# A change to a kernel

A Trainium2 kernel in raw Bass. Each change is traced through the code before it is run; then its result is given, and at the end why.

## The inputs

From the reference program:

~~~python
kernel_name = 'mk_conv_attn_hybrid_d2_conv_nchw512_r2_014330'
~~~

The reference program's inputs, by name, type and shape:

~~~text
x: float32 [8, 256, 32, 32]
L0_conv_gamma: float32 [1, 256, 1, 1]
L0_conv_w_qkv: float32 [768, 256]
L0_conv_w_out: float32 [256, 256]
L0_conv_cpb_w0: float32 [64, 2]
L0_conv_cpb_b0: float32 [64]
L0_conv_cpb_w1: float32 [64, 64]
L0_conv_cpb_b1: float32 [64]
L0_conv_cpb_w2: float32 [8, 64]
L0_conv_cpb_b2: float32 [8]
L1_attn_W: float32 [256, 768]
L1_attn_b: float32 [768]
L1_ffn_gate_weight: float32 [1, 256, 8]
L1_ffn_experts: float32 [8, 256, 256]
~~~

## The kernel

This version passes the check below. Parts that the changes do not touch are left out, as marked.

~~~python
import concourse.bass as bass
from concourse import mybir
from contextlib import ExitStack
def build(nc, x, gamma, wqkv, wout, w1q, b1cols, b1v, gatew, experts, relt, cw0, cb0, cw1, cb1, cw2, cb2,
          ident, rot, etab, out):
    F32, F16, U32 = mybir.dt.float32, mybir.dt.float16, mybir.dt.uint32
    ALU = mybir.AluOpType
    ACT = mybir.ActivationFunctionType
    AX = mybir.AxisListType
    B, C, N = x.shape
    P = 128
    KT = C // P
    NT = N // P
    H, D = 8, C // 8
# ... lines 15 to 20 left out
    E = gatew.shape[1]
    M = N // E
    WS = 64.0
    W1S = 16.0
    QS = float(D) ** -0.5
    CH = 512
    NC = N // CH
# ... lines 28 to 33 left out
    KTU = NT
# ... lines 35 to 37 left out
    edram = nc.dram_tensor("rel_embedding_halves", [2 * D, N], F16).ap()
    qk_dram = [nc.dram_tensor(f"query_key_halves_{i}", [B, G, (4, 6)[i], P, N], F16).ap() for i in range(2)]
    v_dram = [nc.dram_tensor(f"values_{i}", [B, P, NT, C], F32).ap() for i in range(2)]
    row_dram = [nc.dram_tensor(f"token_rows_{i}", [B // 2 * N, C + 1], F32).ap() for i in range(2)]
    o_dram = nc.dram_tensor("attended_halves", [B, P, 2, KT, N], F16).ap()
    x1_dram = nc.dram_tensor("tokens_after_first", [B, P, KT, N], F32).ap()
    t_dram = nc.dram_tensor("tokens_after_attention", [B, P, KT, N], F32).ap()
    ctx = ExitStack()
    with ctx:
        def sb(name, shape, dt):
            return ctx.enter_context(nc.sbuf_tensor(name, shape, dt))
        def sem(name):
            return ctx.enter_context(nc.semaphore(name))
# ... lines 51 to 54 left out
        gates = sb("gates", [P, B * NT * E], F32)
        idf = sb("idf", [P, P], F32)
# ... lines 57 to 63 left out
        PS = ctx.enter_context(nc.psum_tensor("PS", [P, 8, CH], F32))
# ... lines 65 to 73 left out
        with ExitStack() as es:
            def ssem(name):
                return es.enter_context(nc.semaphore(name))
            w_sum = KT * (3 * C + C + 4 * C)
            flat = es.enter_context(nc.sbuf_tensor("set_scratch", [P, 6 * N], F32))
# ... lines 79 to 83 left out
            mirrored = bass.AP(flat, SIDE * SIDE - 1, [[6 * N, H], [-1, SIDE * SIDE]])
            m_high = zf[0:H, 0:SIDE * SIDE].bitcast(F16)[:, 0:SIDE * SIDE]
            m_low = zf[0:H, 0:SIDE * SIDE].bitcast(F16)[:, SIDE * SIDE:2 * SIDE * SIDE]
            e_f = flat[0:D, 4 * N:5 * N]
            e_p = flat[0:D, 5 * N:6 * N].bitcast(F16).rearrange("p (s n) -> p s n", s=2)
# ... lines 89 to 113 left out
            def _(sp):
# ... lines 115 to 117 left out
                sp.dma_start(idf[:], ident).then_inc(cst_in, 16)
# ... lines 119 to 135 left out
                for n in range(BP):
                    sp.dma_start(bass.AP(wdram.tensor, n * HR * W, [[W, HR], [H * SIDE * W, W], [1, W]]),
                                 bass.AP(tdram.tensor, n * HR * SIDE + W - 1, [[SIDE, HR], [-1, W], [1, W]])
# ... lines 139 to 143 left out
            def centre_weights(pe, j):
# ... lines 145 to 152 left out
                for k_ in range(KT):
                    last = nc.tensor.matmul(PS[:, 4 + j % 4, 0:cols.stop - cols.start], cen[:, int(k_ != k), :], st[:, k_, cols],
# ... lines 155 to 157 left out
            def _(pe):
                pe.wait_ge(net_in, 7 * 16)
                for layer, (w_, src, rows) in enumerate(((c_w0, rel, 64), (c_w1, h0, 64), (c_w2, h1, H))):
                    for c in range(NR):
# ... lines 162 to 166 left out
                        nc.tensor.matmul(PS[0:rows, n % 4, 0:RC], w_, src[:, c * RC:(c + 1) * RC],
# ... lines 168 to 171 left out
            def _(act):
                for layer, (dst, b_, rows) in enumerate(((h0, c_b0, 64), (h1, c_b1, 64), (tab, c_b2, H))):
                    for c in range(NR):
                        n = layer * NR + c
                        act.wait_ge(net_mm, n + 1)
                        nc.scalar.activation(dst[:, c * RC:(c + 1) * RC], PS[0:rows, n % 4, 0:RC], ACT.Identity,
                                             bias=b_).then_inc(net_act, 1)
                        j = n - NR
                        if 0 <= j < len(WJ):
                            wd, _, k, cols, scale, _ = WJ[j]
                            act.wait_ge(w_mid, j + 1)
                            nc.scalar.activation(wd[:, 0, k, cols], PS[:, 4 + j % 4, 0:cols.stop - cols.start], ACT.Copy,
# ... lines 184 to 192 left out
                for odd in range(2):
                    for s in range(2):
                        rows = H // 2 * SIDE
                        act.dma_start(turned_bias[(2 * odd + s) * W:(2 * odd + s + 1) * W, :, :].rearrange("p h z -> p (h z)").rearrange(
                            "p (r w) -> p r w", w=W),
                            bass.AP(mdram.tensor, (2 * s + odd) * rows * SIDE, [[1, W], [SIDE, rows], [1, W]])
                            ).then_inc(mir_in, 16)
            @block.gpsimd
            def _(pool):
# ... lines 202 to 206 left out
                nc.gpsimd.tensor_tensor(cen[:, 0, :], idf[:], cen[:, 1, :], ALU.add).then_inc(centring, 1)
            @block.vector
            def _(dve):
                for layer, dst in enumerate((h0, h1)):
                    for c in range(NR):
# ... lines 212 to 214 left out
                        nc.vector.scalar_tensor_tensor(out=v, in0=v, scalar=0.1, in1=v, op0=ALU.mult,
                                                       op1=ALU.max).then_inc(net_dve, 1)
                        if n == NR - 1:
                            dve.wait_ge(g_in, 16)
                            dve.wait_ge(w_in, 16 * len(WL))
                            for k in range(KT):
                                nc.vector.tensor_scalar(WL[0][2][:, k, :], WL[0][2][:, k, :], gam[:, k:k + 1], None,
                                                        ALU.mult).then_inc(g_scaled, 1)
                        j = n - NR
                        if 0 <= j < len(WJ):
                            wd, _, k, cols, scale, _ = WJ[j]
                            dve.wait_ge(w_high, j + 1)
                            nc.vector.scalar_tensor_tensor(
                                out=wd[:, 1, k, cols], in0=PS[:, 4 + j % 4, 0:cols.stop - cols.start], scalar=scale,
                                in1=wd[:, 0, k, cols], op0=ALU.mult, op1=ALU.subtract).then_inc(w_low, 1)
                dve.wait_ge(mir_high, 1)
                nc.vector.tensor_tensor(m_low, mirrored, m_high, ALU.subtract).then_inc(mir_low, 1)
                dve.wait_ge(w_high, len(WJ) + 1)
                nc.vector.scalar_tensor_tensor(out=wout_p[:, 1], in0=WL[1][2], scalar=WS, in1=wout_p[:, 0], op0=ALU.mult,
                                               op1=ALU.subtract)
                dve.wait_ge(e_high, 1)
                nc.vector.scalar_tensor_tensor(out=e_p[:, 1, :], in0=e_f, scalar=W1S, in1=e_p[:, 0, :], op0=ALU.mult,
                                               op1=ALU.subtract).then_inc(e_low, 1)
                dve.wait_ge(cst_in, 48)
                with nc.allow_low_precision(reason="each sum has a single one among zeros"):
                    nc.vector.reduce_sum(eyes[:], bass.AP(idf, W - 1, [[P, P], [-1, W], [W, ROWS]]), AX.X)
                nc.vector.tensor_scalar(bcol[:, 0:4], bcol[:, 0:4], -QS * W1S, None, ALU.mult)
                nc.vector.tensor_scalar(bcol[:, 4:6], bcol[:, 4:6], W1S, None, ALU.mult)
# ... lines 243 to 245 left out
        def batch(dram, b):
            return dram[bass.ds(b, 1)]
        TT = CH // P
        NCH = B * NC
        def token_phase(kind):
            with ExitStack() as es:
                def ssem(name):
                    return es.enter_context(nc.semaphore(f"{name}_{kind}"))
                def tile(name, shape, dt):
                    return es.enter_context(nc.sbuf_tensor(f"{name}_{kind}", shape, dt))
# ... lines 256 to 261 left out
                XR, OR = 4, 3
# ... lines 263 to 272 left out
                if kind == 1:
                    oin = tile("oin", [P, OR, 2, KT, CH], F16)
                    rots = tile("rots", [P, 2, N], F32)
                    tf = tile("tf", [P, 2, 2, CH], F32)
                    rf = tile("rf", [P, 2, CH], F32)
                sems = [ssem(n) for n in ("full", "res", "bn", "agg", "std", "rstd_ok", "scaled", "high", "low", "q_high",
                                          "q_low", "turned", "added", "r_high", "r_low", "vals", "rot_in", "bias_in")]
                (full, res, bn, agg, std, rstd_ok, scaled, high, low, q_high, q_low, turned, added, r_high, r_low, vals,
# ... lines 281 to 303 left out
                def read_out(name):
# ... lines 305 to 311 left out
                    return {"proj": (res, KT * u + m + 1), "tp": (bn, TT * u + 2 * (m + 1)), "bc": (scaled, u + 1),
                            "v": (vals, NV * u + m + 1)}[what]
                def bank(name):
                    return PS[:, at[name] % 8, :]
# ... lines 316 to 319 left out
                with nc.Block() as block:
                    @block.sync
                    def _(sp):
# ... lines 323 to 334 left out
                        def store(u):
# ... lines 336 to 343 left out
                            sp.wait_ge(vals, NV * (u + 1))
                            sp.dma_start(v_dram[kind][b, :, (u % NC) * TT:(u % NC + 1) * TT], vst[:, u % 2]
                                         ).then_inc(v_stored[u % 2], 16)
                        ahead = OR if kind == 1 else XR
                        for u in range(ahead):
# ... lines 349 to 351 left out
                        for u in range(-2, NCH):
# ... lines 353 to 361 left out
                            if u + 2 + ahead - 1 >= ahead and u + 1 + ahead < NCH:
                                load(u + 1 + ahead)
# ... lines 364 to 372 left out
                    def _(pe):
# ... lines 374 to 389 left out
                        for name in order:
# ... lines 391 to 398 left out
                            elif what == "tp":
# ... lines 400 to 403 left out
                                for t in range(2):
                                    for k in range(KT):
                                        tok = slice((2 * m + t) * P, (2 * m + t + 1) * P)
                                        last = nc.tensor.transpose(ps[:, t * C + k * P:t * C + (k + 1) * P],
                                                                   xin[:, u % XR, k, tok], idf[:])
                            elif what == "bc":
                                pe.wait_ge(rstd_ok, u + 1)
                                for t in range(TT):
                                    last = nc.tensor.matmul(ps[:, t * P:(t + 1) * P], rs[:, u % 2, t:t + 1].broadcast_to([P, P]),
                                                            idf[:], start=True, stop=True)
# ... lines 414 to 425 left out
                    def _(act):
# ... lines 427 to 439 left out
                        for name in order:
# ... lines 441 to 458 left out
                            elif what == "v" and kind == 0:
# ... lines 460 to 462 left out
                                nc.scalar.activation(vst[:, u % 2, 2 * m:2 * m + 2, :].rearrange("p t c -> p (t c)"),
                                                     bank(name), ACT.Copy, scale=1.0 / SC).then_inc(vals, 1)
# ... lines 465 to 469 left out
                    def _(pool):
                        def split(c):
                            pool.wait_ge(high, c + 1)
                            nc.gpsimd.tensor_tensor(xl[:, c % 3], xn[:, c % 2], xh[:, c % 3], ALU.subtract).then_inc(low, 1)
                        def add(s):
# ... lines 475 to 477 left out
                            nc.gpsimd.tensor_tensor(rf[:, s % 2, :], tf[:, s % 2, 0, :], tf[:, s % 2, 1, :],
                                                    ALU.add).then_inc(added, 1)
                        def turned_low(u, g):
                            s = u * G + g
                            pool.wait_ge(r_high, s + 1)
                            nc.gpsimd.tensor_tensor(stg[:, u % 2, g, 3, :], rf[:, s % 2, :], stg[:, u % 2, g, 2, :],
                                                    ALU.subtract).then_inc(r_low, 1)
                        for name in order:
# ... lines 486 to 488 left out
                            if kind == 1 and what == "qk":
                                g, w = divmod(m, NQ // G)
                                if w == 1:
                                    add(u * G + g)
# ... lines 493 to 497 left out
                    def _(dve):
# ... lines 499 to 505 left out
                        for name in order:
# ... lines 507 to 510 left out
                            if what == "proj":
                                dve.wait_ge(full, n + 1)
                                dve.wait_ge(loaded[u % XR], 16 * (u // XR + 1))
                                nc.vector.scalar_tensor_tensor(out=xin[:, u % XR, m, :], in0=bank(name), scalar=1.0 / WS,
                                                               in1=xin[:, u % XR, m, :], op0=ALU.mult,
                                                               op1=ALU.add).then_inc(res, 1)
# ... lines 517 to 525 left out
                            elif what == "bc":
# ... lines 527 to 532 left out
                                nc.vector.tensor_tensor(xn[:, u % 2], xin[:, u % XR], bank(name).unsqueeze(1).broadcast_to(
                                    [P, KT, CH]), ALU.mult).then_inc(scaled, 1)
                            elif what == "qk":
# ... lines 536 to 538 left out
                                if kind == 0:
                                    dve.wait_ge(q_high, 2 * s + w + 1)
                                    nc.vector.scalar_tensor_tensor(out=lo, in0=bank(name), scalar=(QS, 1.0)[w] / SC, in1=hi,
                                                                   op0=ALU.mult, op1=ALU.subtract).then_inc(q_low, 1)
                                    continue
                                b_ = bcol[:, w * G + g:w * G + g + 1]
                                if w < 2:
# ... lines 546 to 549 left out
                                    if w == 1:
                                        nc.vector.scalar_tensor_tensor(out=tf[:, s % 2, 1, :], in0=bank(name), scalar=b_,
                                                                       in1=rots[:, 1, tok], op0=ALU.add,
                                                                       op1=ALU.mult).then_inc(turned, 1)
                                if w != 1:
                                    dve.wait_ge(q_high, 2 * s + w // 2 + 1)
                                    nc.vector.scalar_tensor_tensor(out=lo, in0=bank(name), scalar=b_, in1=hi, op0=ALU.add,
                                                                   op1=ALU.subtract).then_inc(q_low, 1)
                                if w == 0:
                                    nc.vector.scalar_tensor_tensor(out=tf[:, s % 2, 0, :], in0=bank(name), scalar=b_,
                                                                   in1=rots[:, 0, tok], op0=ALU.add,
                                                                   op1=ALU.mult).then_inc(turned, 1)
                            elif kind == 1:
# ... lines 563 to 565 left out
                                nc.vector.scalar_tensor_tensor(
                                    out=vst[:, u % 2, 2 * m:2 * m + 2, :], in0=bank(name).rearrange("p (t c) -> p t c", t=2),
                                    scalar=1.0 / SC, in1=bvb[:].unsqueeze(1).broadcast_to([P, 2, C]), op0=ALU.mult,
                                    op1=ALU.add).then_inc(vals, 1)
                reset(sems)
        def attention_first():
            with ExitStack() as es:
                def ssem(name):
                    return es.enter_context(nc.semaphore(f"{name}_af"))
                def tile(name, shape, dt):
                    return es.enter_context(nc.sbuf_tensor(f"{name}_af", shape, dt))
                LEAD = 3 * D
                KS = tile("KS", [P, 2, HG, N], F16)
                QS_ = tile("QS", [P, 2, HG, N], F16)
                KM = tile("KM", [P, 2, N], F16)
                QM = tile("QM", [P, 2, 2, N], F16)
                V = tile("V", [P, 2, NT, C // G], F32)
# ... lines 583 to 591 left out
                max_ps = [PS[:, 2 * i:2 * i + 2, :].rearrange("p a n -> p (a n)") for i in range(2)]
                score_ps = [PS[:, 4 + i, :] for i in range(3)]
                out_ps = PS[:, 7, :]
# ... lines 595 to 609 left out
                def load_group(sp, q, b, g):
                    src = batch(qk_dram[0], b)[:, g].rearrange("a s p n -> (a p) s n")
                    for s, plane in ((0, 2), (1, 0)):
                        into = KM[:, q % 2, 0:CH] if s == 0 else QM[:, q % 2, 0, :]
                        sp.dma_start(into, src[:, plane, 0:CH] if s == 0 else src[:, plane, :]).then_inc(stk[q % 2], 16)
                        for h in range(2):
                            rows, back = slice(h * P // 2, (h + 1) * P // 2), slice((1 - h) * P // 2, (2 - h) * P // 2)
                            into = KM[rows, q % 2, CH:N] if s == 0 else QM[rows, q % 2, 1, :]
                            sp.dma_start(into, src[back, plane, CH:N] if s == 0 else src[back, plane, :]).then_inc(stk[q % 2], 16)
# ... lines 619 to 634 left out
                def max_products(pe, n, u, ms):
                    g, first = queries(u)
                    if ms[0] == MH:
                        pe.wait_ge(max_read, n)
                        nc.tensor.transpose(max_ps[n % 2][0:HG * TT, 0:P], row_min[:], idf[:]).then_inc(max_full, 1)
# ... lines 640 to 651 left out
                def max_reduce(dve, n, u, m):
                    g, first = queries(u)
                    dve.wait_ge(max_full, n + 1)
                    if m < MH:
                        t, j = divmod(m, HG)
                        z = (ZU - W - ROWS * (first // P + t)) * W
                        nc.vector.tensor_tensor_reduce(
                            out=max_ps[n % 2], in0=max_ps[n % 2], in1=bias[:, g * HG + j, z:z + N], scale=-1.0, scalar=3.0e38,
                            op0=ALU.add, op1=ALU.min, accum_out=row_min[:, j * TT + t:j * TT + t + 1]).then_inc(max_read, 1)
# ... lines 661 to 716 left out
                with nc.Fori(0, B // NB) as i_:
                    with nc.Block() as block:
                        @block.sync
                        def _(sp):
# ... lines 721 to 726 left out
                            for u in range(NU):
                                q = u // NC
                                if u % NC == 0:
                                    if q >= 1:
                                        sp.wait_ge(full, u * SU)
                                    load_group(sp, q + 1, (b0 + (q + 1) // G) % B, (q + 1) % G)
                                    if q >= 1:
                                        sp.wait_ge(weighed, u * KTU)
                                    load_values(sp, q + 1, (b0 + (q + 1) // G) % B, (q + 1) % G)
# ... lines 736 to 834 left out
                        def _(pool):
                            def finish(u):
                                pool.wait_ge(taken, u + 1)
                                pool.wait_ge(max_read, job_at[(u, "den")] + 1)
                                nc.gpsimd.tensor_tensor(oS[:, u % 2], oS[:, u % 2], rec[:, u % 2, :], ALU.mult).then_inc(scaled, 1)
# ... lines 840 to 844 left out
                                nc.gpsimd.tensor_tensor(oH[:, 1, :], oS[:, u % 2], oH[:, 0, :],
                                                        ALU.subtract).then_inc(fin, 1)
                            def add_tile(n):
# ... lines 848 to 856 left out
                                nc.gpsimd.tensor_tensor(acc[:, u % 2], so_far, prob[:, n % PR], ALU.add).then_inc(acc_ok, 1)
# ... lines 858 to 877 left out
        def attention_keys_first():
            with ExitStack() as es:
                def ssem(name):
                    return es.enter_context(nc.semaphore(f"{name}_kf"))
                def tile(name, shape, dt):
                    return es.enter_context(nc.sbuf_tensor(f"{name}_kf", shape, dt))
                QHH, KHL, QL, KH1 = range(4)
                LEAD = 2 * D
                stacks = tile("stacks", [P, 2, 4, HG, N], F16)
                V = tile("V", [P, 2, NT, C], F32)
                res_ = tile("res", [P, 2, KT, N], F32)
# ... lines 889 to 898 left out
                max_ps = [PS[:, 2 * i:2 * i + 2, :].rearrange("p a n -> p (a n)") for i in range(2)]
                score_ps = [PS[:, 4 + i, :] for i in range(2)]
                out_ps = PS[:, 6, :]
                den_ps = PS[:, 7, :]
# ... lines 903 to 937 left out
                def max_product(pe, n, u, m):
                    slot, first = queries(u)
                    if m == MH:
                        pe.wait_ge(max_read, n)
                        nc.tensor.transpose(max_ps[n % 2][0:HG * TT, 0:P], row_min[:], idf[:]).then_inc(max_full, 1)
# ... lines 943 to 952 left out
                def max_reduce(dve, n, u, m):
# ... lines 954 to 956 left out
                    else:
                        nc.vector.tensor_scalar(max_row[:, u % 2, :], max_ps[n % 2][0:HG * TT, 0:P], -1.0 / (W1S * W1S), None,
                                                ALU.mult).then_inc(max_read, 1)
# ... lines 960 to 970 left out
                with nc.Block() as block:
                    @block.sync
                    def _(sp):
# ... lines 974 to 980 left out
                        for q in range(2):
                            sp.dma_start(stacks[D:2 * D, q, KH1], edram[0:D, :].unsqueeze(1).broadcast_to([D, HG, N])
# ... lines 983 to 1010 left out
                with nc.Fori(0, B // NB) as i_:
                    with nc.Block() as block:
                        @block.sync
                        def _(sp):
                            b0 = i_ * NB
                            load_residual(sp, 0, b0)
                            for u in range(NU):
                                q, bb = u // NC, u // UB
                                if u % NC == 0:
                                    if q >= 1:
                                        sp.wait_ge(full, u * SU)
                                    load_group(sp, q + 1, (b0 + (q + 1) // G) % B, (q + 1) % G)
                                if u % UB == 0:
                                    if bb >= 1:
                                        sp.wait_ge(weighed, u * KTU)
                                    load_values(sp, bb + 1, (b0 + bb + 1) % B)
# ... lines 1027 to 1121 left out
                        def _(pool):
                            def finish(u):
# ... lines 1124 to 1127 left out
                                nc.gpsimd.tensor_tensor(oN[:], oS[:, u % 2, :], rec[:, u % 2, :], ALU.mult).then_inc(scaled, 1)
# ... lines 1129 to 1131 left out
                                nc.gpsimd.tensor_tensor(r, r, oN[:], ALU.add).then_inc(fin, 1)
                            def add_tile(n):
# ... lines 1134 to 1142 left out
                                nc.gpsimd.tensor_tensor(acc[:, u % 2], so_far, prob[:, n % PR], ALU.add).then_inc(acc_ok, 1)
# ... lines 1144 to 1152 left out
                                if u >= 2:
                                    dve.wait_ge(scaled, u - 1)
                                c = slice(piece * CH // PIECES, (piece + 1) * CH // PIECES)
                                nc.vector.reciprocal(rec[:, u % 2, c], den_ps[:, c]).then_inc(recd, 1)
                            for n in range(NU * KTU + REC + PIECES):
                                if n < NU * KTU:
                                    for u, m in step_jobs[n]:
                                        max_reduce(dve, job_at[(u, m)], u, m)
                                u, piece = n // KTU - 1, n % KTU - REC
                                if u >= 0 and 0 <= piece < PIECES:
                                    reciprocal(u, piece)
                    reset(sems)
        token_phase(0)
        attention_first()
        turned.close()
        token_phase(1)
        attention_keys_first()
        def tail():
            BE, HB_, RW, CHK = B * E, B // 2, C + 1, B * NC
            NF = BE // 2
            NE_ = KT * E * C // CH
            GR, RR, FR, OR = 8, 8, 4, 3
            with ExitStack() as es:
                def ssem(name):
                    return es.enter_context(nc.semaphore(f"{name}_t"))
                def tile(name, shape, dt):
                    return es.enter_context(nc.sbuf_tensor(f"{name}_t", shape, dt))
                EC = E * C
                ex_f = zf[:, 0:KT * EC].rearrange("p (k n) -> p k n", k=KT)
                ex_p = zf[:, KT * EC:2 * KT * EC].bitcast(F16).rearrange("p (s k n) -> p s k n", s=2, k=KT)
                xin = zf[:, 10240:10240 + XR_ * KT * CH].rearrange("p (r k n) -> p r k n", r=XR_, k=KT)
                rows = tile("rows", [P, 3, TT, RW], F32)
                xh = tile("xh", [P, 3, KT, CH], F16)
                xl = tile("xl", [P, 3, KT, CH], F16)
                st6 = tile("st6", [P, 2, TT, 6], F32)
                mv = tile("mv", [P, 2, TT, 2], F32)
                sd = tile("sd", [P, 2, TT], F32)
                lg = tile("lg", [P, 2, TT, E], F32)
                gate_f = tile("gate_f", [P, KT, E], F32)
                one = tile("one", [P, P], F32)
# ... lines 1193 to 1203 stand in the diff
                cf = tile("cf", [P, BE], F32)
                G_ = tile("G", [P, BE, RW], F32)
                R_ = tile("R", [P, RR, RW], F32)
                gh = tile("gh", [P, 3, C], F16)
                gl = tile("gl", [P, 3, C], F16)
                FT_ = tile("FT", [P, FR, TT, RW], F32)
                osb = zf[:, 10240:10240 + OR * KT * CH].rearrange("p (r k n) -> p r k n", r=OR, k=KT)
                (gate_in, ex_in, centring, g_mid, g_high, g_low, turned, copied, bn, agg, std, rstd_ok, high, low, logit,
                 scaled, gated, e_mid, e_high, e_low, prt, tot, ch, g_t, m_t, tk, k_t, fills,
                 idx_ok, tr, gh_ok, gl_ok, cf_ok, mm, r_ok, f_tr, f_act, f_dve) = (ssem(n) for n in (
                     "gate_in", "ex_in", "centring", "g_mid", "g_high", "g_low", "turned", "copied", "bn", "agg", "std",
                     "rstd_ok", "high", "low", "logit", "scaled", "gated", "e_mid", "e_high", "e_low", "prt", "tot", "ch", "g_t", "m_t", "tk", "k_t", "fills", "idx_ok", "tr", "gh_ok",
                     "gl_ok", "cf_ok", "mm", "r_ok", "f_tr", "f_act", "f_dve"))
                loaded = [ssem(f"loaded{i}") for i in range(XR_)]
                row_st = [ssem(f"row_st{i}") for i in range(3)]
                fetched = [ssem(f"fetched{i}") for i in range(GR)]
                put = [ssem(f"put{i}") for i in range(RR)]
                f_in = [ssem(f"f_in{i}") for i in range(FR)]
                f_out = [ssem(f"f_out{i}") for i in range(OR)]
                g4 = gates[:].rearrange("p (b t e) -> p b t e", b=B, t=NT)
                tp = [PS[:, 2 * i:2 * i + 2, :].rearrange("p a n -> p (a n)") for i in range(2)]
                g_ps = [PS[:, 4 + i, :] for i in range(2)]
                def fetch_of(n):
                    return fetched[n % GR], 16 * (n // GR + 1)
                def put_of(n):
                    return put[n % RR], 16 * (n // RR + 1)
                def who(n):
                    h, r = divmod(n, NF)
                    e, bl = divmod(r, HB_)
                    return h, e, (h * HB_ + bl) * E + e
                def half_rows(u):
                    b, h = divmod(u, NC)
                    r0 = (b % HB_) * N + h * CH
                    return row_dram[b // HB_][r0:r0 + CH, :].rearrange("(t p) c -> p t c", p=P)
                def final_at(n):
                    if n == BE + 1:
                        return range((BE - NF - 5) // 4 + 1, CHK)
                    if n >= NF + 5 and (n - NF - 5) % 4 == 0:
                        return [(n - NF - 5) // 4]
                    return []
                with nc.Block() as block:
# ... lines 1245 to 1276 left out
                    def _(pe):
                        pe.wait_ge(gate_in, 16)
                        pe.wait_ge(centring, 2)
                        for m in range(KT):
                            for k in range(KT):
                                last = nc.tensor.matmul(PS[:, 7, m * E:(m + 1) * E], cen[:, int(k != m), :], gate_f[:, k, :],
                                                        start=(k == 0), stop=(k == KT - 1))
                        last.then_inc(g_mid, 1)
                        def centre(j):
                            m, q = j % KT, j // KT
                            if j == 0:
                                pe.wait_ge(ex_in, 16 * KT)
                            if j == 1:
                                pe.wait_ge(g_low, 1)
                            if j >= 2:
                                pe.wait_ge(e_low, j - 1)
                            for k in range(KT):
                                last = nc.tensor.matmul(PS[:, 6 + j % 2, :], cen[:, int(k != m), :],
                                                        ex_f[:, k, q * CH:(q + 1) * CH], start=(k == 0), stop=(k == KT - 1))
                            last.then_inc(e_mid, 1)
                        for s in range(CHK + 2):
                            if s < CHK:
                                pe.wait_ge(loaded[s % XR_], 16 * (s // XR_ + 1))
                                if s >= 2:
                                    pe.wait_ge(copied, s - 1)
                                for t in range(TT):
                                    for k in range(KT):
                                        last = nc.tensor.transpose(tp[s % 2][:, t * C + k * P:t * C + (k + 1) * P],
                                                                   xin[:, s % XR_, k, t * P:(t + 1) * P], idf[:])
                                last.then_inc(turned, 1)
                            u = s - 2
                            if u >= 0:
                                if u == 0:
                                    pe.wait_ge(g_low, 1)
                                pe.wait_ge(low, KT * (u + 1))
                                if u >= 2:
                                    pe.wait_ge(scaled, u - 1)
                                for t in range(TT):
                                    n = 0
                                    for k in range(KT):
                                        for src, w in ((xh, 0), (xh, 1), (xl, 0)):
                                            last = nc.tensor.matmul(g_ps[u % 2][:, t * E:(t + 1) * E],
                                                                    src[:, u % 3, k, t * P:(t + 1) * P], gate_p[:, w, k, :],
                                                                    start=(n == 0), stop=(n == 3 * KT - 1))
                                            n += 1
                                last.then_inc(logit, 1)
                            if s >= 2 and s % 2 == 1 and s // 2 - 1 < NE_:
                                centre(s // 2 - 1)
# ... lines 1325 to 1337 stand in the diff
                                pe.wait_ge(*fetch_of(n))
                                if n >= 2:
                                    pe.wait_ge(gl_ok, n - 1)
                                for k in range(KT):
                                    last = nc.tensor.transpose(PS[:, 2 + n % 2, k * P:(k + 1) * P],
                                                               G_[:, n, k * P:(k + 1) * P], idf[:])
                                last.then_inc(tr, 1)
                            m = n - 1
                            if 0 <= m < BE:
                                e = who(m)[1]
                                if m == 0:
                                    pe.wait_ge(e_low, NE_)
                                pe.wait_ge(gl_ok, m + 1)
                                if m >= 2:
                                    pe.wait_ge(r_ok, m - 1)
                                i = 0
                                for k in range(KT):
                                    for src, w in ((gh, 0), (gh, 1), (gl, 0)):
                                        last = nc.tensor.matmul(PS[:, 4 + m % 2, 0:C], src[:, m % 3, k * P:(k + 1) * P],
                                                                ex_p[:, w, k, e * C:(e + 1) * C], start=(i == 0),
                                                                stop=(i == 3 * KT - 1))
                                        i += 1
                                last.then_inc(mm, 1)
                            for u in final_at(n):
                                pe.wait_ge(f_in[u % FR], 16 * (u // FR + 1))
                                if u >= 2:
                                    pe.wait_ge(f_act, u - 1)
                                    pe.wait_ge(f_dve, u - 1)
                                for k in range(KT):
                                    for t in range(TT):
                                        last = nc.tensor.transpose(PS[:, 6 * (u % 2) + k, t * P:(t + 1) * P],
                                                                   FT_[:, u % FR, t, k * P:(k + 1) * P], idf[:])
                                last.then_inc(f_tr, 1)
                    @block.scalar
                    def _(act):
                        act.wait_ge(g_mid, 1)
                        nc.scalar.activation(gate_p[:, 0], PS[:, 7, 0:KT * E].rearrange("p (k e) -> p k e", k=KT), ACT.Copy,
                                             scale=WS).then_inc(g_high, 1)
                        for s in range(CHK + 2):
                            if s < CHK:
# ... lines 1378 to 1392 left out
                            if s >= 2 and s % 2 == 1 and s // 2 - 1 < NE_:
                                j = s // 2 - 1
                                act.wait_ge(e_mid, j + 1)
                                nc.scalar.activation(ex_p[:, 0, j % KT, j // KT * CH:(j // KT + 1) * CH], PS[:, 6 + j % 2, :],
# ... lines 1397 to 1403 left out
                        for n in range(BE + 2):
                            if n < BE:
# ... lines 1406 to 1408 left out
                                nc.scalar.copy(gh[:, n % 3, :], PS[:, 2 + n % 2, 0:C]).then_inc(gh_ok, 1)
                            for u in final_at(n):
# ... lines 1411 to 1413 left out
                                nc.scalar.copy(osb[:, u % OR, 0, :], PS[:, 6 * (u % 2), :]).then_inc(f_act, 1)
# ... lines 1415 to 1418 left out
                    def _(pool):
                        nc.gpsimd.tensor_tensor(cen[:, 0, :], idf[:], ones[:], ALU.subtract).then_inc(centring, 1)
                        nc.gpsimd.memset(cen[:, 1, :], -1.0 / C).then_inc(centring, 1)
                        nc.gpsimd.memset(one[:], 1.0).then_inc(fills, 1)
                        for b in range(B):
                            nc.gpsimd.memset(boff[:, b * E:(b + 1) * E], float((b % HB_) * N)).then_inc(fills, 1)
                        nc.gpsimd.memset(R_[:], 0.0).then_inc(fills, 1)
                        for u in range(CHK):
# ... lines 1427 to 1429 left out
                            for k in range(KT):
                                nc.gpsimd.tensor_tensor(xl[:, u % 3, k], xin[:, u % XR_, k], xh[:, u % 3, k],
                                                        ALU.subtract).then_inc(low, 1)
                        def fetch(n):
# ... lines 1434 to 1436 left out
                            nc.gpsimd.indirect_dma_start(
                                out=G_[:, n, :], out_offset=None, in_=row_dram[h],
                                in_offset=bass.IndirectOffsetOnAxis(ap=idxT[:, c:c + 1], axis=0),
                                bounds_check=HB_ * N - 1).then_inc(fetched[n % GR], 16)
                        def scatter(n):
# ... lines 1442 to 1445 left out
                            nc.gpsimd.indirect_dma_start(
                                out=row_dram[h], out_offset=bass.IndirectOffsetOnAxis(ap=idxT[:, c:c + 1], axis=0),
                                in_=R_[:, n % RR, :], in_offset=None,
                                bounds_check=HB_ * N - 1).then_inc(put[n % RR], 16)
                        pool.wait_ge(rows_out, 1)
                        pool.wait_ge(idx_ok, 1)
                        for n in range(NF):
                            fetch(n)
                        for n in range(BE):
# ... lines 1455 to 1458 left out
                            if n + NF < BE:
                                fetch(n + NF)
                    @block.vector
                    def _(dve):
                        dve.wait_ge(g_high, 1)
                        nc.vector.scalar_tensor_tensor(out=gate_p[:, 1], in0=PS[:, 7, 0:KT * E].rearrange("p (k e) -> p k e", k=KT),
                                                       scalar=WS, in1=gate_p[:, 0], op0=ALU.mult,
                                                       op1=ALU.subtract).then_inc(g_low, 1)
                        for s in range(CHK + 3):
# ... lines 1468 to 1474 left out
                                    dve.wait_ge(bn, TT * s + t + 1)
                                    nc.vector.bn_aggr(mv[:, s % 2, t, :], st6[:, s % 2, t, :]).then_inc(agg, 1)
                            u = s - 1
                            if 0 <= u < CHK:
                                dve.wait_ge(std, u + 1)
                                nc.vector.reciprocal(rows[:, u % 3, :, C], sd[:, u % 2, :]).then_inc(rstd_ok, 1)
                            u = s - 2
                            if 0 <= u < CHK:
                                dve.wait_ge(logit, u + 1)
                                dve.wait_ge(rstd_ok, u + 1)
                                nc.vector.tensor_tensor(lg[:, u % 2], g_ps[u % 2][:, 0:TT * E].rearrange("p (t e) -> p t e", t=TT),
                                                        rows[:, u % 3, :, C:C + 1].broadcast_to([P, TT, E]),
                                                        ALU.mult).then_inc(scaled, 1)
                                dve.wait_ge(scaled, u + 1)
                                nc.vector.tensor_scalar(gates[:, u * TT * E:(u + 1) * TT * E],
                                                        lg[:, u % 2].rearrange("p t e -> p (t e)"), 1.0 / WS, GATE_EPS,
                                                        ALU.mult, ALU.max).then_inc(gated, 1)
                            if s >= 2 and s % 2 == 1 and s // 2 - 1 < NE_:
                                j = s // 2 - 1
                                cols = slice(j // KT * CH, (j // KT + 1) * CH)
                                dve.wait_ge(e_high, j + 1)
                                nc.vector.scalar_tensor_tensor(out=ex_p[:, 1, j % KT, cols], in0=PS[:, 6 + j % 2, :], scalar=WS,
                                                               in1=ex_p[:, 0, j % KT, cols], op0=ALU.mult,
                                                               op1=ALU.subtract).then_inc(e_low, 1)
                        dve.wait_ge(gated, CHK)
                        chain = [0]
                        def link(ins):
                            chain[0] += 1
                            ins.then_inc(ch, 1)
                            dve.wait_ge(ch, chain[0])
                        p3 = part[:].rearrange("p (b e) -> p b e", b=B)
                        r3 = rcp[:].rearrange("p (b e) -> p b e", b=B)
                        rt = rcp[:].rearrange("p (b t) -> p b t", b=B)
                        pt3 = part[:].rearrange("p (b t) -> p b t", b=B)
                        for n in range(SINKHORN):
                            nc.vector.reduce_sum(p3, g4.rearrange("p b t e -> p b e t"), AX.X).then_inc(prt, 1)
                            dve.wait_ge(tot, n + 1)
                            link(nc.vector.reciprocal(rcp[:], PS[:, 2, 0:BE]))
                            link(nc.vector.tensor_tensor(g4, g4, r3.unsqueeze(2).broadcast_to([P, B, NT, E]), ALU.mult))
# ... lines 1514 to 1534 stand in the diff
                                c = who(n)[2]
                                dve.wait_ge(gh_ok, n + 1)
                                if n >= 3:
                                    dve.wait_ge(mm, n - 2)
                                nc.vector.tensor_tensor(gl[:, n % 3, :], PS[:, 2 + n % 2, 0:C], gh[:, n % 3, :],
                                                        ALU.subtract).then_inc(gl_ok, 1)
                                dve.wait_ge(*fetch_of(n))
                                nc.vector.tensor_scalar(cf[:, n:n + 1], G_[:, n, C:C + 1], valT[:, c:c + 1], 1.0 / WS,
                                                        ALU.mult, ALU.mult).then_inc(cf_ok, 1)
                            m = n - 1
                            if 0 <= m < BE:
                                dve.wait_ge(mm, m + 1)
                                dve.wait_ge(cf_ok, m + 1)
                                if m >= RR:
                                    dve.wait_ge(*put_of(m - RR))
                                nc.vector.scalar_tensor_tensor(out=R_[:, m % RR, 0:C], in0=PS[:, 4 + m % 2, 0:C],
                                                               scalar=cf[:, m:m + 1], in1=G_[:, m, 0:C], op0=ALU.mult,
                                                               op1=ALU.add).then_inc(r_ok, 1)
                            for u in final_at(n):
                                dve.wait_ge(f_tr, u + 1)
                                if u >= OR:
                                    dve.wait_ge(f_out[u % OR], 16 * (u // OR))
                                nc.vector.tensor_copy(osb[:, u % OR, 1, :], PS[:, 6 * (u % 2) + 1, :]).then_inc(f_dve, 1)
        rows_out = sem("rows_out")
        XR_ = 4
        tail()
def kernel(**inputs):
    import numpy as np
    import concourse.bacc as _bacc
    from concourse import mybir as _mybir
    from concourse.bass_utils import run_bass_kernel_spmd as _run
    a = {k: np.asarray(v) for k, v in inputs.items()}
    B, C, HH, WW = a["x"].shape
    N, H = HH * WW, 8
    D = C // H
    con = np.ascontiguousarray
    wqkv = con(a["L0_conv_w_qkv"].T)
    wout = con(a["L0_conv_w_out"].T)
    w1 = a["L1_attn_W"].reshape(C, H, 3, D)
# ... lines 1574 to 1584 left out
    ang = div[:, None] * np.arange(N)[None, :]
# ... lines 1586 to 1589 left out
    data = {
        "x": con(a["x"].reshape(B, C, N)),
# ... lines 1592 to 1603 left out
    out = nc.dram_tensor("out_0", [B, C, N], _mybir.dt.float32, kind="ExternalOutput").ap()
    build(nc, **args, out=out)
    res = _run(nc, [{f"in_{k}": v for k, v in data.items()}], core_ids=[0])
    return res.results[0]["out_0"].reshape(B, C, HH, WW)
~~~

## The check

Each version is built for the chip and then run in the instruction-level simulator with its race detector on. The run must end, and the outputs must be finite and agree with the reference within bounds. A version can fail by a data race, a semaphore race, a deadlock, NaN or inf, wrong values, a read of memory that it has not written, or a refusal by the build. The simulator fills memory that was never written with NaN and refuses most reads of bytes that still belong to an earlier tile. The race detector takes semaphore waits and drains, with what follows from them, as order. Queue order serves between TensorE's matmuls and transposes, except in the row-tile case below; on another engine it does not order a compute instruction's write after an earlier compute instruction's read, whatever the distance. It also counts as data races, when nothing orders them, two engines on one PSUM bank and 32-partition quadrant, reads included; two matmuls from different row tiles of one tiling mode into one bank and quadrant; and two Pool instructions in which different Q7 cores both read or both write the same 16 partitions, the cores being counted from each operand's start partition. A wait on an engine's compute instruction covers its earlier compute instructions. Most reads of SBUF or PSUM bytes last written under another tensor's name are refused, padding included.

## Change 1, to the kernel above

~~~diff
--- before.py
+++ after.py
@@ -1193,11 +1193,14 @@
                 cen = tile("cen", [P, 2, P], F32)
                 part = tile("part", [P, BE], F32)
                 rcp = tile("rcp", [P, BE], F32)
-                gsrc = tile("gsrc", [P, NT, BE], F32)
-                gW = tile("gW", [BE, N], F32)
-                vals = tile("vals", [BE, M], F32)
-                idx = tile("idx", [BE, M], U32)
-                idxf = tile("idxf", [BE, M], F32)
+                gsrc = tile("gsrc", [P, TT, 2 * BE], F32)
+                gW = tile("gW", [2 * BE, CH], F32)
+                vals = tile("vals", [2 * BE, M], F32)
+                idx = tile("idx", [2 * BE, M], U32)
+                idxf = tile("idxf", [2 * BE, M], F32)
+                facing = tile("facing", [2 * BE, M], F32)
+                ahead = tile("ahead", [P, BE], F32)
+                apart = tile("apart", [P, BE], F32)
                 boff = tile("boff", [P, BE], F32)
                 idxT = tile("idxT", [P, BE], U32)
                 valT = tile("valT", [P, BE], F32)
@@ -1325,13 +1328,13 @@
                         for n in range(SINKHORN):
                             pe.wait_ge(prt, n + 1)
                             nc.tensor.matmul(PS[:, 2, 0:BE], one[:], part[:], start=True, stop=True).then_inc(tot, 1)
-                        pe.wait_ge(g_t, 1)
-                        for t in range(NT):
-                            last = nc.tensor.transpose(PS[0:BE, t // 4, (t % 4) * P:(t % 4 + 1) * P], gsrc[:, t, :], idf[:])
+                        pe.wait_ge(g_t, 2)
+                        for t in range(TT):
+                            last = nc.tensor.transpose(PS[:, 0, t * P:(t + 1) * P], gsrc[:, t, :], idf[:])
                         last.then_inc(m_t, 1)
-                        pe.wait_ge(tk, 2)
-                        nc.tensor.transpose(PS[:, 3, 0:BE], idxf[:], idf[0:BE, 0:BE])
-                        nc.tensor.transpose(PS[:, 3, BE:2 * BE], vals[:], idf[0:BE, 0:BE]).then_inc(k_t, 1)
+                        pe.wait_ge(tk, 4)
+                        nc.tensor.transpose(PS[:, 3, 0:2 * BE], idxf[:], idf[:])
+                        nc.tensor.transpose(PS[:, 3, 2 * BE:4 * BE], facing[:], idf[:]).then_inc(k_t, 1)
                         pe.wait_ge(idx_ok, 2)
                         for n in range(BE + 2):
                             if n < BE:
@@ -1514,21 +1517,34 @@
                             link(nc.vector.reduce_sum(pt3, g4, AX.X))
                             link(nc.vector.reciprocal(rt, pt3))
                             link(nc.vector.tensor_tensor(g4, g4, rt.unsqueeze(3).broadcast_to([P, B, NT, E]), ALU.mult))
-                        nc.vector.tensor_copy(gsrc[:].rearrange("p t (b e) -> p t b e", b=B),
-                                              g4.rearrange("p b t e -> p t b e")).then_inc(g_t, 1)
+                        for h in range(2):
+                            nc.vector.tensor_copy(gsrc[:, :, h * BE:(h + 1) * BE].rearrange("p t (b e) -> p t b e", b=B),
+                                                  g4[:, :, h * TT:(h + 1) * TT].rearrange("p b t e -> p t b e")).then_inc(g_t, 1)
                         dve.wait_ge(m_t, 1)
-                        link(nc.vector.tensor_copy(gW[:].rearrange("p (a n) -> p a n", a=2), PS[0:BE, 0:2, :]))
+                        link(nc.vector.tensor_copy(gW[:], PS[:, 0, :]))
                         for r in range(M // 8):
                             top = vals[:, 8 * r:8 * r + 8]
                             link(nc.vector.max(top, gW[:]))
                             link(nc.vector.max_index(idx[:, 8 * r:8 * r + 8], top, gW[:]))
                             if r + 1 < M // 8:
                                 link(nc.vector.match_replace(gW[:], top, gW[:], -1.0))
-                        nc.vector.tensor_copy(idxf[:], idx[:]).then_inc(tk, 2)
+                        def backwards(t_):
+                            return bass.AP(t_, BE * M + M - 1, [[M, BE], [-1, M]])
+                        nc.vector.tensor_copy(idxf[0:BE, :], idx[0:BE, :]).then_inc(tk, 1)
+                        nc.vector.tensor_scalar(idxf[BE:2 * BE, :], backwards(idx), float(CH), None, ALU.add).then_inc(tk, 1)
+                        nc.vector.tensor_copy(facing[0:BE, :], vals[0:BE, :]).then_inc(tk, 1)
+                        nc.vector.tensor_copy(facing[BE:2 * BE, :], backwards(vals)).then_inc(tk, 1)
                         dve.wait_ge(k_t, 1)
                         dve.wait_ge(fills, B + 2)
-                        nc.vector.tensor_tensor(idxT[:], PS[:, 3, 0:BE], boff[:], ALU.add).then_inc(idx_ok, 1)
-                        nc.vector.tensor_copy(valT[:], PS[:, 3, BE:2 * BE]).then_inc(idx_ok, 1)
+                        i_a, i_b, v_a, v_b = (PS[:, 3, n * BE:(n + 1) * BE] for n in range(4))
+                        link(nc.vector.tensor_copy(cf[:], v_b))
+                        nc.vector.tensor_tensor(valT[:], v_a, cf[:], ALU.max).then_inc(idx_ok, 1)
+                        link(nc.vector.tensor_tensor(ahead[:], v_a, cf[:], ALU.is_ge))
+                        link(nc.vector.tensor_copy(rcp[:], i_b))
+                        link(nc.vector.tensor_tensor(apart[:], i_a, rcp[:], ALU.subtract))
+                        link(nc.vector.tensor_tensor(boff[:], rcp[:], boff[:], ALU.add))
+                        link(nc.vector.tensor_tensor(apart[:], apart[:], ahead[:], ALU.mult))
+                        nc.vector.tensor_tensor(idxT[:], apart[:], boff[:], ALU.add).then_inc(idx_ok, 1)
                         dve.wait_ge(idx_ok, 2)
                         for n in range(BE + 2):
                             if n < BE:
~~~

### Trace

1. The diff, hunk by hunk.
 - Tiles: `gsrc` becomes [P, TT, 2*BE], `gW` [2*BE, CH], and `vals`, `idx`, `idxf` grow to 2*BE rows. `facing`, `ahead` and `apart` are new.
 - TensorE: `g_t` is awaited at 2. TT transposes go into bank 0. `tk` is awaited at 4. Two full transposes go into bank 3, columns 0:2*BE and 2*BE:4*BE.
 - VectorE: there are two `gsrc` copies, one `gW` copy from bank 0, and four instructions that fill `idxf` and `facing`. A merge chain follows through `cf`, `valT`, `ahead`, `rcp`, `apart`, `boff`, `idxT`. `idx_ok` now comes first from `valT` and then from `idxT`.

2. Shapes. `idf[:]` is 128 by 128 and serves as identity for an input with 2*BE partitions, so BE = 64. `idxT` is [P, BE] and receives M rows, so M = 128. With M = N // E and N = 2*CH = 1024 (the two halves and the old two-bank copy), E = 8 and B = 8. So NT = 8 and TT = 4. `gsrc` has 4*128 = 512 floats per partition, as before. `gW` falls from 4096 to 2048 bytes. The additions are 512 + 256 + 256 bytes, so the total shrinks.

3. Is the split layout right? For h = 0 the copy takes `g4[:, :, 0:4]` into columns 0:64, and for h = 1 it takes 4:8 into 64:128. Each increments `g_t` by one, which gives the 2 awaited. Transpose t puts [128,128] at bank 0, columns 128t to 128t+127, and t = 3 ends at 511. Partition 64+be then holds tokens 512 to 1023 at positions 0 to 511. `m_t` is incremented on the last transpose, and matmuls complete in program order, so the `gW` copy sees all four.

4. Top-M loop, 16 trips. r = 0 writes `vals` and `idx` columns 0:8, then replaces with -1. r = 15 writes 120:128 without a replace. Every instruction passes through `link`, so `dve.wait_ge(ch, chain[0])` makes the last `idx` visible before the four fillers. Each half has 512 candidates for 128 places, which is enough.

5. Does `backwards` address correctly? The offset is 64*128 + 127, that is partition 64, element 127. Dim 0 steps 128 elements, exactly one row, over 64 partitions, and the second dim runs down to element 0. The partition comes from dim 0 alone, as the Trainium skill's SBUF page requires. Input and output both start at partition 64. The uint32 values stay below 512 and adding 512 is exact in fp32. The four increments reach `tk` = 4, and all of `idxf` and `facing` is written before `pe.wait_ge(tk, 4)` passes.

6. Bank 3: the first transpose yields i_a in columns 0:64 and i_b in 64:128. The second yields v_a in 128:192 and v_b in 192:256. `i_a, i_b, v_a, v_b` match this order. `k_t` sits on the second transpose and covers the first.

7. Is the merge the true top 128? Half a descends and half b ascends after the reversal. Taking the larger of a_i and b_(127-i) gives the top 128 of the union. The index is (i_a - i_b)*ahead + i_b + boff, which is exact in fp32. The changed order within an expert is harmless, since index and value travel in the same slot.

8. VectorE rules in the chain. Each `tensor_tensor` has at most one PSUM input, because v_b and i_b are first copied to `cf` and `rcp`. Same-engine read-after-write passes through `link` everywhere, and `apart` and `boff` are both linked before `idxT` reads them. The `valT` instruction reads linked `cf`. The later write of `cf[:, n:n+1]` comes after `dve.wait_ge(idx_ok, 2)`, which covers the reads. Pool's memsets of `boff` are covered by `dve.wait_ge(fills, B + 2)`. That closes.

9. Who else waits on `idx_ok`? TensorE waits for 2 before writing bank 2 and then bank 3. The second increment is on `idxT`, after every bank 3 read, so that order holds. VectorE waits for 2 as well. Pool has `pool.wait_ge(rows_out, 1)` and `pool.wait_ge(idx_ok, 1)`, then `for n in range(NF): fetch(n)`, whose gather reads `idxT[:, c:c + 1]`.

10. Before the change, the first `idx_ok` increment stood on the `tensor_tensor` that wrote `idxT`, so 1 was enough. Now the value becomes 1 when `valT` is done. At that moment the `ahead`, `rcp`, `apart`, `boff` and second `apart` instructions, and the write of `idxT`, are all still to come. Pool proceeds at 1, and fetch(0) reads column `who(0)[2]` = 0 of `idxT` while VectorE may be writing it or has yet to.

11. Could another wait close this? `rows_out` belongs to the stored token rows, and its increment is in unprinted lines. Rows are finished from `rstd_ok` and the transposes, with no stated tie to `idxT`. Three lines at the head of `fetch` are left out. GR = 8 semaphores serve as a ring there, and a wait on an earlier fetch would not order the first one. No printed line orders VectorE's `idxT` write against the Pool gather. Later gathers have no printed wait at 2 either.

12. How does it show? The `idxT` write and the gather's read touch the same SBUF bytes without an order, and this holds whatever the timing. If the gather reads early enough, it also meets bytes that no one has written under `idxT`, a refusal of the other kind. Six VectorE instructions remain against the software descriptor path's latency of about 1 µs, so that second form depends on timing.

13. Weighing: the layout, the merge arithmetic, the PSUM use and the TensorE counts hold. The swapped meaning of `idx_ok` = 1 leaves the Pool gathers unordered with the `idxT` write. The expected first report is a data race on `idxT`, with a read of unwritten bytes as the nearest alternative.

Verdict before the run: it fails with a data race (chance of passing: 4 in 100).

### Result

The version failed with a data race.

~~~text
RaceCondition: Single-core race (core 0)
WRITE(idxT_t) without proper synchronization with prior op READ(idxT_t) that updates fetched0_t to 16, but this WRITE only waited on fetched0_t >= 0 since its last clear or decrement (48 increments before that are not counted).
Prior Instruction I-34561 :  PL DMACopy out=[dt.float32@G_t_set:[[16448, 128], [1, 257]]] in=[dt.float32@token_rows_0_set:[[257, 4096], [1, 257]], dt.uint32@idxT_t_set:[[64, 128], [1, 1]], R[Pool_val_4095_34559]] queue=qPoolDynamic mode=Copy oob_is_err=True cce_op=AluOpType.bypass single_packet=False ant_dge_precooked=False  update:S[fetched0_t]+=16
Current Instruction I-35704 : DVE TensorTensor wait:S[ch_t]>=94 out=[dt.uint32@idxT_t_set:[[64, 128], [1, 64]]] in=[dt.float32@apart_t_set:[[64, 128], [1, 64]], dt.float32@boff_t_set:[[64, 128], [1, 64]]] op=AluOpType.add  update:S[idx_ok_t]++1
~~~

## Trying a fix

Step 10 found this fault: the gather I-34561, updating fetched0_t, reads idxT_t, and the VectorE write I-35704, waiting only for ch_t>=94, is unordered with it. Pool must wait for the second idx_ok increment, as TensorE and VectorE already do.

~~~diff
--- before.py
+++ after.py
@@ -1452,5 +1452,5 @@
                                 bounds_check=HB_ * N - 1).then_inc(put[n % RR], 16)
                         pool.wait_ge(rows_out, 1)
-                        pool.wait_ge(idx_ok, 1)
+                        pool.wait_ge(idx_ok, 2)
                         for n in range(NF):
                             fetch(n)
~~~

The value 2 is reached only when the idxT write completes, so every gather, and every scatter issued later in Pool order, follows it. VectorE needs no gather before that increment, since its first fetch_of wait stands after the write; hence no cycle of waits appears. The remaining risk is a fault the race hid, such as wrong values from the reversed access patterns or the merge, but steps 5 to 8 hold on recount. Chance of passing: 90 in 100.

The patched version passed the check.

The patched version passed, which confirms that awaiting the second `idx_ok` increment orders the gathers after the `idxT` write; it was not run on a chip. The patch cures the fault and keeps the whole change. It adds no order beyond what the dependency needs, because the second increment is on the `idxT` write itself. Moving the `valT` instruction below that write should mend it too.

## Why change 1 failed

The deciding rule comes from the check: conflicting accesses on two engines need an order from semaphore waits or drains. In the passing kernel the first `idx_ok` increment sat on the write of `idxT`, so a wait for 1 protected the gathers.

The Trainium skill's overview says that engines run in parallel and synchronise only through semaphores, so a chip could be harmed too: the gather could use stale offsets and fetch wrong rows.

The trace in hindsight. The verdict before the run was right. Steps 9 and 10 decided it, by asking what `idx_ok` at 1 covers for Pool; step 10's list of pending instructions matches the code, and step 12's six is right. Step 11 rested on left-out lines at the head of `fetch` and in the `rows_out` path; the failing result settles that nothing there orders the pair, and the patched version passes with the one wait raised. Step 12's doubt is settled for the failing run: the race was reported, and no read of unwritten bytes. The message shows the pair as a write after the read, since the gather was met first. Step 2's sizes fit the printed `[[64, 128], [1, 64]]` and `[257, 4096]`.

To carry over. When a change reorders or adds instructions that increment one shared semaphore, check for every waiter, the ones at lower counts on other engines included, which reads and writes each count now certifies.
